# A change to a kernel

A Trainium2 kernel in raw Bass. Each change is traced through the code before it is run; then its result is given, and at the end why.

## The inputs

The reference program's inputs, by name, type and shape:

~~~text
L0_attn_X: float32 [4, 1024, 128]
L0_attn_Wq: float32 [128, 128]
L0_attn_bq: float32 [128]
L0_attn_Wk: float32 [128, 128]
L0_attn_bk: float32 [128]
L0_attn_Wv: float32 [128, 128]
L0_attn_bv: float32 [128]
L0_attn_Wo: float32 [128, 128]
L0_attn_bo: float32 [128]
L0_ffn_Wqkv: float32 [6, 128, 3072]
L0_ffn_q_scale: float32 [6, 64]
L0_ffn_k_scale: float32 [6, 64]
L0_ffn_Wo: float32 [6, 1024, 128]
L0_ffn_ln_g: float32 [6, 128]
L0_ffn_ln_b: float32 [6, 128]
L0_ffn_W1: float32 [6, 128, 682]
L0_ffn_b1: float32 [6, 682]
L0_ffn_W2: float32 [6, 341, 128]
L0_ffn_b2: float32 [6, 128]
L0_c: float32 [4, 128]
L0_wmod: float32 [128, 768]
~~~

## The kernel

This version passes the check below. Parts that the changes do not touch are left out, as marked.

~~~python
from contextlib import ExitStack
import numpy as np
import concourse.bass as bass
# ... lines 4 to 9 stand in the diff
P = 128
B, S, D = 4, 1024, 128
NT = S // P
H, DH = 16, 8
NL = 6
LH, LD = 16, 64
INNER = LH * LD
WIN = 32
# ... lines 18 to 20 left out
QB = 64
KB = QB + WIN
# ... lines 23 to 27 left out
GH = 4
NG = B * H // GH
VW = 32
class Count:
    def __init__(self, sem, per=1):
        self.sem, self.per = sem, per
    def at(self, n, k=None):
        k = self.per if k is None else k
        if isinstance(n, tuple):
            base, off = n
            return base * self.per + (self.per * off + k)
        return self.per * n + k
    def wait(self, engine, n, k=None):
        engine.wait_ge(self.sem, self.at(n, k))
def build(nc, ins, out):
    pe, act, dve, pool, sp = nc.tensor, nc.scalar, nc.vector, nc.gpsimd, nc.sync
    whole = ExitStack()
    def sb(ctx, name, shape, dt=F32):
        return ctx.enter_context(nc.sbuf_tensor(name, shape, dt))
    def ps(ctx, name, shape, dt=F32):
        return ctx.enter_context(nc.psum_tensor(name, shape, dt))
    def count(ctx, name, per=1):
        return Count(ctx.enter_context(nc.semaphore(name)), per)
    X = sb(whole, "X", [P, B, NT, D])
    ident = sb(whole, "ident", [P, P])
    ident_b = sb(whole, "ident_b", [P, P], BF16)
# ... lines 54 to 60 left out
    first = ExitStack()
# ... lines 62 to 65 left out
    rows = sb(first, "rows", [1, 2, D])
    with ExitStack() as c:
# ... lines 68 to 83 left out
        for dst, src in ((cT[:, :], ins["cT"]), (wmod[:, :], ins["wmod"]), (X[:, :, :, :], x_dram),
                         (woT[:, :], ins["woT"]), (rows[:, 0, :], ins["bv"]), (rows[:, 1, :], ins["bo"])):
# ... lines 86 to 95 left out
        def step(ins_):
            nonlocal n_v
            n_v += 1
            ins_.then_inc(s_v.sem, 1)
            dve.wait_ge(s_v.sem, n_v)
# ... lines 101 to 105 left out
        step(dve.tensor_tensor(out=sig[:, 0, :], in0=cT[:, :], in1=sig[:, 2, :], op=ALU.mult))
        pe.wait_ge(s_v.sem, n_v)
        pe.wait_ge(s_in.sem, 16 * 6)
        for j in range(6):
            mm = pe.matmul(p_mod[:, j, :], wmod[:, j * D:(j + 1) * D], sig[:, 0, :], start=True, stop=True)
# ... lines 111 to 116 left out
        step(dve.tensor_tensor(out=tmp[:, 0, :, :], in0=gates, in1=tmp[:, 0, :, :], op=ALU.max))
# ... lines 118 to 120 left out
        step(dve.tensor_tensor(out=gates, in0=tmp[:, 0, :, :], in1=tmp[:, 1, :, :], op=ALU.mult))
# ... lines 122 to 134 left out
    with ExitStack() as c:
# ... lines 136 to 161 left out
        for dst, src in ((wT[0][:, :], ins["wqT"]), (wT[1][:, :], ins["wkT"]), (wT[2][:, :], ins["wvT"]),
                         (bias[:, 0:1], ins["bq"]), (bias[:, 1:2], ins["bk"])):
# ... lines 164 to 194 left out
        def chunk(n, b, u, fresh):
# ... lines 196 to 199 left out
            for j in range(CT):
                mm = pe.transpose(p_t[:, u, j * P:(j + 1) * P], hn[:, u, j, :], ident[:, :])
# ... lines 202 to 213 left out
            for j in range(CT):
                pe.matmul(p_v[:, u, j, :], hT[:, u, j * P:(j + 1) * P], wT[2][:, :], start=True, stop=False)
                mm = pe.matmul(p_v[:, u, j, :], ones[0:1, :], rows[:, 0, :], start=False, stop=True)
# ... lines 217 to 253 left out
    with ExitStack() as c:
        QA = sb(c, "QA", [KROWS, 2, 2, GH, 512], BF16)
        KA = sb(c, "KA", [KROWS, 2, GH, S], BF16)
        VG = sb(c, "VG", [P, 2, NT, GH, VW])
        E = sb(c, "E", [P, 4, GH, 512])
# ... lines 259 to 265 left out
        p_o = ps(c, "p_o", [P, 2, 512])
        HU = 16
# ... lines 268 to 276 left out
        s_pv = count(c, "s_pv", 16)
# ... lines 278 to 289 left out
        def add(n, d):
            return (n[0], n[1] + d) if isinstance(n, tuple) else n + d
        def heads(hg):
            return slice(hg * GH, hg * GH + GH) if isinstance(hg, int) else bass.ds(hg * GH, GH)
        def load(n, b, hg, p, reuse):
            if reuse:
                s_st.wait(sp, add(n, -2))
            for i in range(NPART):
                for j in range(NPART):
# ... lines 299 to 304 left out
                    sp.dma_start(KA[r:r + DH, p, :, :], k[:, heads(hg), :]).then_inc(s_ld.sem, 16)
        def values(n, b, hg, p, reuse):
            if reuse:
# ... lines 308 to 324 stand in the diff
                              negate=True).then_inc(s_mr.sem, 1)
        def max_rows(n, p, qh, reuse):
            k = qh * (HU + 1) + HU
            slot = k % 2
            s_mr.wait(pe, n, k)
            pe.transpose(p_max[0:GH * 4, slot, 0:P], negmax[:, qh, :, :].rearrange("p c q -> p (c q)"),
                         ident[:, :]).then_inc(s_mx.sem, 1)
            s_mx.wait(dve, n, k + 1)
            dve.tensor_copy(nm[:, qh, :], p_max[0:GH * 4, slot, 0:P]).then_inc(s_mr.sem, 1)
            s_mr.wait(dve, n, k + 1)
            if reuse:
                s_md.wait(dve, add(n, -1), 32 * (qh + 1))
            dve.tensor_copy(nmb[:, qh, 0, :], nm[:, qh, :]).then_inc(s_mb.sem, 1)
            s_mb.wait(dve, n, 2 * qh + 1)
            dve.tensor_tensor(out=nmb[:, qh, 1, :], in0=nm[:, qh, :], in1=nmb[:, qh, 0, :],
                              op=ALU.subtract).then_inc(s_mb.sem, 1)
            s_mb.wait(sp, n, 2 * qh + 2)
            for j in range(2):
                sp.dma_start(QA[MROW + j:MROW + j + 1, p, qh, :, :],
                             nmb[:, qh, j, :]).then_inc(s_md.sem, 16)
        def score(n, p, s, c_, reuse):
            qh, kb = divmod(s, 8)
            i = 4 * s + c_
            if i >= 2:
                s_ex.wait(pe, n, i - 1)
            elif reuse:
                s_ex.wait(pe, add(n, -1), 64 + i - 1)
            if kb == 0 and c_ == 0:
                s_md.wait(pe, n, 32 * (qh + 1))
            pe.matmul(p_s[:, i % 2, :], KA[:, p, c_, kb * P:(kb + 1) * P], QA[:, p, qh, c_, :],
                      start=True, stop=True).then_inc(s_st.sem, 1)
            s_st.wait(act, n, i + 1)
            if c_ == 0 and (s >= 4 or reuse):
# ... lines 358 to 379 stand in the diff
            mm.then_inc(s_ot.sem, 1)
            s_ot.wait(dve, n, qh + 1)
            o = p_o[:, qh, :].rearrange("p (q c w) -> p q c w", q=4, w=VW)
            dve.reciprocal(rsum[:, qh, :, :], o[:, :, :, DH]).then_inc(s_rc.sem, 1)
            s_rc.wait(dve, n, qh + 1)
            a = AO[:, b, 4 * qh:4 * qh + 4, :].rearrange("p q (g c d) -> p q g c d", g=H // GH, d=DH)
            a = a[:, :, hg, :, :]
            dve.tensor_tensor(out=a, in0=o[:, :, :, 0:DH],
                              in1=rsum[:, qh, :, :].unsqueeze(3).broadcast_to([P, 4, GH, DH]),
                              op=ALU.mult).then_inc(s_ao.sem, 1)
        def group(n, p, at, nxt, prev, reuse):
            for s in range(16):
# ... lines 392 to 428 stand in the diff
        group(1, 1, where[1], where[2], where[0], True)
        with nc.Fori(1, NG // 2 - 1) as it:
            b0, hp = it // 2, it % 2
            g0 = (it * 2, 0)
            nb, nh = (it + 1) // 2, (it + 1) % 2
            pb, ph = (it - 1) // 2, (it - 1) % 2
            group(g0, 0, (b0, hp * 2), (b0, hp * 2 + 1), (pb, ph * 2 + 1), True)
            group((it * 2, 1), 1, (b0, hp * 2 + 1), (nb, nh * 2), (b0, hp * 2), True)
# ... lines 437 to 442 stand in the diff
        ao = sb(c, "ao", [P, B, D])
        aoT = sb(c, "aoT", [P, B, P])
        gated = sb(c, "gated", [P, B, D])
# ... lines 446 to 461 left out
        with nc.Fori(0, NT) as t:
# ... lines 463 to 465 left out
            for b in range(B):
                mm = pe.transpose(p_t[:, b, :], ao[:, b, :], ident[:, :])
# ... lines 468 to 471 left out
            for b in range(B):
                pe.matmul(p_w[:, b, :], aoT[:, b, :], woT[:, :], start=True, stop=False)
                mm = pe.matmul(p_w[:, b, :], ones[0:1, :], rows[:, 1, :], start=False, stop=True)
# ... lines 475 to 513 left out
    with ExitStack() as c:
# ... lines 515 to 518 left out
        for b in range(B):
            sp.dma_start(XM[:, b, :, :], x_mid[:, b, :, :]).then_inc(s_l.sem, 16)
        for b in range(B):
            dve.tensor_tensor(out=X[:, b, :, :], in0=X[:, b, :, :],
                              in1=gate_b[:, b, :].unsqueeze(1).broadcast_to([P, NT, D]),
                              op=ALU.mult).then_inc(s_f.sem, 1)
            dve.wait_ge(s_f.sem, 2 * b + 1)
            dve.wait_ge(s_l.sem, 16 * B)
            dve.tensor_tensor(out=X[:, b, :, :], in0=X[:, b, :, :], in1=XM[:, b, :, :],
                              op=ALU.add).then_inc(s_f.sem, 1)
            s_f.wait(sp, b)
            sp.dma_start(out_dram[:, b, :, :], X[:, b, :, :]).then_inc(s_out.sem, 16)
        sp.wait_ge(s_out.sem, 16 * B)
    whole.close()
# ... lines 533 to 539 stand in the diff
    W2 = sb(c, "W2", [P, len(CH), D])
    b1 = sb(c, "b1", [P, 2, len(CH)])
    b2 = sb(c, "b2", [1, D])
# ... lines 543 to 561 stand in the diff
    V = sb(c, "V", [KB, 2, INNER])
    ET = sb(c, "ET", [KB, LH, P])
    OT = sb(c, "OT", [P, LH // 2, P])
    x1 = sb(c, "x1", [P, B, D])
    FS = sb(c, "FS", [P, B, P + 1])
    fx = sb(c, "fx", [P, B, D])
# ... lines 568 to 593 stand in the diff
            (qks[:, par, 1, :, hf:LD], ins["qk_scale"][l, :, 0:hf].partition_broadcast(P)),
            (Wo[:, par, 0:4, :], ins["Wo"][l, 0:4 * P].rearrange("(a p) n -> p a n", p=P)),
            (Wo[:, par, 4:8, :], ins["Wo"][l, 4 * P:8 * P].rearrange("(a p) n -> p a n", p=P)),
        ):
            sp.dma_start(dst, src).then_inc(s_wa.sem, 16)
    def load_ff(l):
        for dst, src in (
            (W1[:, :], ins["W1"][l]),
            (W2[:, 0:2, :], ins["W2"][l, 0:2 * P].rearrange("(a p) n -> p a n", p=P)),
            (W2[0:FF - 2 * P, 2, :], ins["W2"][l, 2 * P:FF]),
            *((b1[0:w, :, i], ins["b1"][l].rearrange("(i f) -> f i", i=2)[lo:lo + w]) for i, (lo, w) in enumerate(CH)),
            (b2[:, :], ins["b2"][l].unsqueeze(0)),
            (ln[:, 0:1], ins["ln_g"][l].unsqueeze(1)),
            (ln[:, 1:2], ins["ln_b"][l].unsqueeze(1)),
        ):
            with nc.allow_non_contiguous_dma("small columns"):
                sp.dma_start(dst, src).then_inc(s_wf.sem, 16)
    class At:
        def __init__(self, u, first=False):
            self.u, self.first = u, first
            self.tile = u * B
            self.t, self.t_prev, self.t_next = u % NT, (u + NT - 1) % NT, (u + 1) % NT
            self.layer, self.par = u // NT, u // NT % 2
# ... lines 617 to 622 stand in the diff
    def wait_once(e, name, base, d, k):
        k = s[name].per if k is None else k
        if waited.get((e.engine, name), (-99, 0)) >= (d, k):
            return
        waited[e.engine, name] = (d, k)
        s[name].wait(e, (base, d), k)
    def wait(e, name, at, d, k=None):
        if not (at.first and d < 0):
            wait_once(e, name, at.tile, d, k)
    def waitf(e, name, at, k=None, d=-1):
        wait_once(e, name, at.u, d, k)
    def inc(i, name, n=1):
        return i.then_inc(s[name].sem, n)
    class Ring:
        def __init__(self):
            self.n, self.last = 0, [None] * NR
        def take(self, at):
            r = self.n % NR
            self.n += 1
            if self.last[r]:
# ... lines 643 to 645 left out
                else:
                    waitf(pe, name, at, k, d)
            self.last[r] = None
            return r
        def read(self, r, name, d, k, kind="tile"):
            self.last[r] = (kind, name, d, k)
        def next_step(self):
            self.last = [x and (x[0], x[1], x[2] - (B if x[0] == "tile" else 1), x[3]) for x in self.last]
    ring = Ring()
    hc = D // 2
    def read_input(at, t, prev):
# ... lines 657 to 691 stand in the diff
        return a.rearrange("p (i h e) -> p i h e", i=2, e=LD)
    def square(at, d):
        wait(act, "qke", at, d)
        wait(act, "ss", at, d - 1, 1)
        inc(act.activation(SQ[:, :], QK[:, :], ACT.Square), "sq")
    def rotate_cos(at, d):
        wait(dve, "qke", at, d)
        wait(dve, "tq", at, d - 2)
        waitf(dve, "tab", at, d=0)
        inc(dve.tensor_tensor(out=view_qk(T1[:, d % 2, :]), in0=view_qk(QK[:, :]),
                              in1=tab[:, 0].unsqueeze(2).broadcast_to([P, 2, LH, LD]), op=ALU.mult), "t1")
    def rotate_sin(at, d):
        p, hf = d % 2, LD // 2
        q, t2 = view_qk(QK[:, :]), view_qk(T2[:, :])
        wait(dve, "ad", at, d - 1)
# ... lines 707 to 712 left out
        inc(pool.tensor_tensor(out=T1[:, p, :], in0=T1[:, p, :], in1=T2[:, :], op=ALU.add), "ad")
    def norms(at, d):
        p = d % 2
        wait(dve, "sq", at, d)
        inc(dve.reduce_sum(ss[:, p, :], SQ[:, :].rearrange("p (h e) -> p h e", e=LD), axis=AX.X), "ss")
        wait(dve, "ss", at, d, 1)
        inc(dve.tensor_scalar_max(ss[:, p, :], ss[:, p, :], 1e-24), "ss")
        wait(pool, "ss", at, d, 2)
        inc(pool.tensor_tensor(out=rn[:, p, :], in0=ss[:, p, :], in1=power[:, :], op=ALU.pow), "pw")
    def normalise(at, d):
        p = d % 2
        wait(dve, "ad", at, d)
        wait(dve, "pw", at, d)
        t1 = T1[:, p, :].rearrange("p (h e) -> p h e", e=LD)
        inc(dve.tensor_tensor(out=t1, in0=t1, in1=rn[:, p, :].unsqueeze(2).broadcast_to([P, 2 * LH, LD]),
                              op=ALU.mult), "no")
# ... lines 729 to 735 stand in the diff
        wait(pe, "no", at, d)
        for j in range(4):
            r = ring.take(at)
            for i in range(4):
                mm = pe.transpose(R[:, r, i * P:(i + 1) * P], T1[:, p, (4 * j + i) * P:(4 * j + i + 1) * P], ident[:, :])
            inc(mm, "tq")
# ... lines 742 to 752 stand in the diff
        wait(pe, "kh", at, d)
# ... lines 754 to 767 stand in the diff
        m = mx[:, p, 8 * hf:8 * hf + 8].rearrange("p (a j) -> p a j", a=2)
        e = E[:, p, 8 * hf:8 * hf + 8, :].rearrange("p (a j) k -> p a j k", a=2)
        wait(dve, "s", at, d, hf + 1)
        inc(dve.reduce_max(m, view, axis=AX.X), "mx")
        wait(dve, "mx", at, d, hf + 1)
        if hf == 0:
            wait(dve, "pt", at, d - 2)
        inc(dve.tensor_tensor(out=e, in0=view, in1=m.unsqueeze(3).broadcast_to([P, 2, 4, KB]),
                              op=ALU.subtract), "sub")
    def exponentials(at, d, hf):
        wait(act, "sub", at, d, hf + 1)
        e = E[:, d % 2, 8 * hf:8 * hf + 8, :]
        inc(act.activation(e, e, ACT.Exp), "ex")
    def divide(at, d):
        p = d % 2
        wait(dve, "ex", at, d)
        inc(dve.reduce_sum(sm[:, p, 0, :], E[:, p, :, :], axis=AX.X), "sum")
        wait(dve, "sum", at, d)
        wait(dve, "pn", at, d - 2)
        inc(dve.reciprocal(sm[:, p, 1, :], sm[:, p, 0, :]), "rc")
        wait(pool, "rc", at, d)
        inc(pool.tensor_tensor(out=E[:, p, :, :], in0=E[:, p, :, :],
                               in1=sm[:, p, 1, :].unsqueeze(2).broadcast_to([P, LH, KB]), op=ALU.mult), "pn")
    def project_v(at, d):
        b = d % B
# ... lines 793 to 801 stand in the diff
    def transpose_e(at, d):
        p = d % 2
        wait(pe, "pn", at, d)
        for j in range(4):
            r = ring.take(at)
            for i in range(4):
                mm = pe.transpose(R[0:KB, r, i * P:(i + 1) * P], E[:, p, 4 * j + i, :], ident[:, :])
            inc(mm, "pt")
            wait(act, "pt", at, d, j + 1)
            inc(act.activation(ET[:, 4 * j:4 * j + 4, :], R[0:KB, r, :].rearrange("p (i n) -> p i n", i=4),
# ... lines 812 to 818 stand in the diff
            r = ring.take(at)
            for j in range(4):
                pair = 4 * hf + j
                for g in range(2):
                    for par in range(2):
                        mm = pe.matmul(R[par * LD:(par + 1) * LD, r, j * P + g * QB:j * P + (g + 1) * QB],
                                       V[:, g, (2 * pair + par) * LD:(2 * pair + par + 1) * LD],
                                       ET[:, 8 * hf + 4 * par + j, g * QB:(g + 1) * QB], start=True, stop=True,
                                       skip_group_check=True)
            inc(mm, "pv")
            wait(act, "pv", at, d, hf + 1)
# ... lines 830 to 835 stand in the diff
            mm = pe.matmul(R[:, r, 0:D], OT[:, pair, :], Wo[:, at.parity(d), pair, :], start=(pair == 0),
                           stop=(pair == LH // 2 - 1))
        inc(mm, "wo")
        wait(dve, "wo", at, d)
        t = at.time(d)
        inc(dve.tensor_tensor(out=x1[:, b, :], in0=R[:, r, 0:D], in1=X[:, b, t, :], op=ALU.add), "x1")
# ... lines 842 to 918 stand in the diff
                pe.matmul(R[:, r, b * P:(b + 1) * P], HH[0:w, i, b * P:(b + 1) * P], W2[0:w, i, :],
# ... lines 920 to 1014 stand in the diff
    for e in (pool, dve, act, pe):
        e.wait_ge(s_one.sem, 6)
    for e in (pe, dve):
# ... lines 1018 to 1035 stand in the diff
            sp.wait_ge(s["f5"].sem, s["f5"].at(l * NT - 1))
# ... lines 1037 to 1048 stand in the diff
    f32 = np.float32
    half = np.arange(0, LD, 2, dtype=f32)
    inv = (f32(1.0) / np.power(f32(10000.0), half / f32(LD))).astype(f32)
    t = np.arange(S, dtype=f32)
# ... lines 1053 to 1062 left out
        q_k.append(np.stack([cos * scale, sin * sign * scale]))
    r = np.stack(q_k, 2)
    rope = np.ascontiguousarray(r.reshape(2, NT, P, 2, LD).transpose(2, 1, 0, 3, 4)).astype(f32)
    q = np.arange(P)
# ... lines 1067 to 1077 stand in the diff
    a = {k: np.asarray(v) for k, v in inputs.items()}
    rope, mask = tables()
    arrays = {
        "X": a["L0_attn_X"], "wqT": a["L0_attn_Wq"].T, "wkT": a["L0_attn_Wk"].T, "wvT": a["L0_attn_Wv"].T,
# ... lines 1082 to 1091 left out
    ins = {k: nc.dram_tensor(f"in_{k}", v.shape, mybir.dt.from_np(v.dtype), kind="ExternalInput").ap()
# ... lines 1093 to 1097 left out
~~~

## The check

Each version is built for the chip and then run in the instruction-level simulator with its race detector on. The run must end, and the outputs must be finite and agree with the reference within bounds. A version can fail by a data race, a semaphore race, a deadlock, NaN or inf, wrong values, a read of memory that it has not written, or a refusal by the build. The simulator fills memory that was never written with NaN and refuses most reads of bytes that still belong to an earlier tile.

## Change 1, to the kernel above

~~~diff
--- before.py
+++ after.py
@@ -4,6 +4,7 @@
 from concourse import mybir
 F32 = mybir.dt.float32
 BF16 = mybir.dt.bfloat16
+F32R = mybir.dt.float32r
 ALU = mybir.AluOpType
 ACT = mybir.ActivationFunctionType
 AX = mybir.AxisListType
@@ -308,17 +309,19 @@
                 s_pv.wait(pool, add(n, -2))
             pool.tensor_copy(VG[:, p, :, :, 0:DH + 1], VA[:, b, :, heads(hg), :]).then_inc(s_vg.sem, 1)
         unit_log = {}
-        def max_unit(n, p, qh, i, reuse):
+        def max_unit(n, p, qh, i, reuse, halves=(0, 1)):
             k = qh * (HU + 1) + i
             c_, qt = divmod(i, 4)
-            if reuse or k >= 2:
+            if 0 in halves and (reuse or k >= 2):
                 s_mr.wait(pe, n if k >= 2 else add(n, -1), k - 1 if k >= 2 else 2 * HU + 2 + k - 1)
             if i == 0 and qh == 0:
                 s_ld.wait(pe, n)
             slot = k % 2
-            for j in range(2):
+            for j in halves:
                 mm = pe.matmul(p_max[:, slot, j * 512:(j + 1) * 512], QA[0:NPROD, p, qh, c_, qt * P:(qt + 1) * P],
                                KA[0:NPROD, p, c_, j * 512:(j + 1) * 512], start=True, stop=True)
+            if 1 not in halves:
+                return
             mm.then_inc(s_mx.sem, 1)
             s_mx.wait(dve, n, k + 1)
             dve.tensor_reduce(negmax[:, qh, c_, qt:qt + 1], p_max[:, slot, :], axis=AX.X, op=ALU.max,
@@ -358,22 +361,30 @@
                 s_pv.wait(act, n if s >= 4 else add(n, -1), s - 3 if s >= 4 else s + 13)
             act.activation(E[:, s % 4, c_, :], p_s[:, i % 2, :], ACT.Exp, scale=DH ** -0.5)\
                 .then_inc(s_ex.sem, 1)
-        def weigh(n, p, s, reuse):
+        def weigh(n, p, s, reuse, halves=(0, 1)):
             qh, kb = divmod(s, 8)
+            if kb == 0:
+                if 0 not in halves:
+                    return
+                lo, hi = 0, 512
+            else:
+                lo, hi = 256 * halves[0], 256 * (halves[-1] + 1)
             s_ex.wait(pe, n, 4 * s + 4)
             if s == 0:
                 s_vg.wait(pe, n)
             if kb == 0 and reuse:
                 s_ao.wait(pe, add(n, -1), qh + 1)
             for c_ in range(GH):
-                mm = pe.matmul(p_o[c_ * VW:(c_ + 1) * VW, qh, :], VG[:, p, kb, c_, :], E[:, s % 4, c_, :],
+                mm = pe.matmul(p_o[c_ * VW:(c_ + 1) * VW, qh, lo:hi], VG[:, p, kb, c_, :], E[:, s % 4, c_, lo:hi],
                                start=(kb == 0), stop=(kb == 7), skip_group_check=True)
-            mm.then_inc(s_pv.sem, 1)
-        def result(n, b, hg, qh, reuse):
+            if hi == 512:
+                mm.then_inc(s_pv.sem, 1)
+        def result_copy(n, qh, reuse):
             s_pv.wait(dve, n, 8 * (qh + 1))
             if reuse:
                 s_ot.wait(dve, add(n, -1), qh + 1)
             dve.tensor_copy(OE[:, qh, :], p_o[:, qh, :]).then_inc(s_oe.sem, 1)
+        def result(n, b, hg, qh, reuse):
             s_oe.wait(pe, n, qh + 1)
             for qt in range(4):
                 mm = pe.transpose(p_o[:, qh, qt * P:(qt + 1) * P], OE[:, qh, qt * P:(qt + 1) * P], ident[:, :])
@@ -392,37 +403,46 @@
                 if s == 0 and nxt:
                     load(add(n, 1), *nxt, 1 - p, reuse)
                     values(add(n, 1), *nxt, 1 - p, reuse)
+                if s < 6:
+                    units = [(n, p, 1, 4 + 2 * s + i, True) for i in range(2)]
+                elif s < 14:
+                    units = nxt and [(add(n, 1), 1 - p, 0, 2 * (s - 6) + i, True) for i in range(2)]
+                else:
+                    units = nxt and [(add(n, 1), 1 - p, 1, 2 * (s - 14) + i, True) for i in range(2)]
+                w = (n, p, s - 1, reuse) if s > 0 else prev and (add(n, -1), 1 - p, 15, True)
                 score(n, p, s, 0, reuse)
+                if units and s % 8 != 6:
+                    max_unit(*units[0])
                 score(n, p, s, 1, reuse)
-                if s > 0:
-                    weigh(n, p, s - 1, reuse)
-                elif prev:
-                    weigh(add(n, -1), 1 - p, 15, True)
+                if w:
+                    weigh(*w, halves=(0,))
+                if s == 6:
+                    max_rows(n, p, 1, reuse)
+                if s == 14 and nxt:
+                    max_rows(add(n, 1), 1 - p, 0, True)
+                score(n, p, s, 2, reuse)
+                if units:
+                    max_unit(*units[0 if s % 8 == 6 else 1])
+                score(n, p, s, 3, reuse)
+                if w:
+                    weigh(*w, halves=(1,))
+                if units and s % 8 == 6:
+                    max_unit(*units[1])
                 if s == 2 and prev:
+                    result_copy(add(n, -1), 1, True)
+                if s == 3 and prev:
                     result(add(n, -1), *prev, 1, True)
                 if s == 10:
+                    result_copy(n, 0, reuse)
+                if s == 11:
                     result(n, *at, 0, reuse)
-                score(n, p, s, 2, reuse)
-                units = []
-                if s < 6:
-                    lo, hi = HU * s // 6, HU * (s + 1) // 6
-                    units = [(n, p, 1, i, reuse or True) for i in range(lo, hi)]
-                elif s < 14 and nxt:
-                    units = [(add(n, 1), 1 - p, 0, i, True) for i in range(2 * (s - 6), 2 * (s - 6) + 2)]
-                for u in units[:1]:
-                    max_unit(*u)
-                score(n, p, s, 3, reuse)
-                for u in units[1:]:
-                    max_unit(*u)
-                if s == 5:
-                    max_rows(n, p, 1, reuse)
-                if s == 13 and nxt:
-                    max_rows(add(n, 1), 1 - p, 0, True)
         load(0, 0, 0, 0, False)
         values(0, 0, 0, 0, False)
         for i in range(HU):
             max_unit(0, 0, 0, i, False)
         max_rows(0, 0, 0, False)
+        for i in range(4):
+            max_unit(0, 0, 1, i, False)
         HG = H // GH
         where = [(g // HG, g % HG) for g in range(NG)]
         group(0, 0, where[0], where[1], None, False)
@@ -437,6 +457,7 @@
         group(NG - 2, 0, where[-2], where[-1], where[-3], True)
         group(NG - 1, 1, where[-1], None, where[-2], True)
         weigh(NG - 1, 1, 15, True)
+        result_copy(NG - 1, 1, True)
         result(NG - 1, *where[-1], 1, True)
         nc.all_engine_barrier()
     with ExitStack() as c:
@@ -533,7 +554,9 @@
 def layers(nc, ins, X, ident, ident_b, ones, spare, sb, ps, count):
     pe, act, dve, pool, sp = nc.tensor, nc.scalar, nc.vector, nc.gpsimd, nc.sync
     c = ExitStack()
-    Wqkv = sb(c, "Wqkv", [P, 2, 3 * INNER])
+    Wqkv = sb(c, "Wqkv", [P, 2, 2, 3 * INNER], F32R)
+    share = 3 * INNER // NT
+    Wraw = sb(c, "Wraw", [P, share])
     Wo = sb(c, "Wo", [P, 2, LH // 2, D])
     qks = sb(c, "qks", [P, 2, 2, 2, LD])
     W1 = sb(c, "W1", [P, 2 * FF])
@@ -543,19 +566,20 @@
     ln = sb(c, "ln", [P, 2])
     rope = sb(c, "rope", [P, NT, 2, 2, LD])
     tab = sb(c, "tab", [P, 2, 2, LD])
-    mask = sb(c, "mask", [P, NT, 4 * KB], BF16)
+    mask = sb(c, "mask", [P, 2, 4 * KB], BF16)
     power = sb(c, "power3", [P, 2 * LH])
     begun = sb(c, "begun", [P, NT])
     xin = sb(c, "xin", [P, B, D])
-    XS = sb(c, "XS", [P, B, WIN + P + 1])
+    XS = sb(c, "XS", [P, B, 2, WIN + P + 1], F32R)
     QK = sb(c, "QK", [P, 2 * INNER])
     SQ = sb(c, "SQ", [P, 2 * INNER])
     T1 = sb(c, "T1", [P, 2, 2 * INNER])
     T2 = sb(c, "T2", [P, 2 * INNER])
     ss = sb(c, "ss", [P, 2, 2 * LH])
     rn = sb(c, "rn", [P, 2, 2 * LH])
-    qT = sb(c, "qT", [P, 2, LH // 2, P])
-    kT = sb(c, "kT", [P, B, LH // 2, WIN + P])
+    qT = sb(c, "qT", [P, LH // 2, P])
+    kT = sb(c, "kT", [P, LH // 2, WIN + P])
+    kH = sb(c, "kH", [P, B, LH // 2, WIN])
     E = sb(c, "Ew", [P, 2, LH, KB])
     mx = sb(c, "mx", [P, 2, LH])
     sm = sb(c, "sm", [P, 2, 2, LH])
@@ -568,26 +592,26 @@
     fst = sb(c, "fst", [P, B, 6])
     fmv = sb(c, "fmv", [P, B, 2])
     frs = sb(c, "frs", [P, B])
-    fn = sb(c, "fn", [P, B, D])
     fnT = sb(c, "fnT", [P, B * P])
     G = sb(c, "G", [P, 2, B * P])
     HH = sb(c, "HH", [P, len(CH), B * P])
     NR = 4
     R = ps(c, "R", [P, NR, 512])
     PS = ps(c, "PS", [P, 4, 512])
-    names = dict(xi=1, tab=1, xT=1, hal=1, xs=2, qk=4, qke=4, sq=1, t1=1, t2=1, ss=2, pw=1, ad=1, no=1,
-                 tq=4, kh=1, te=4, s=2, mx=2, sub=2, ex=2, sum=1, rc=1, pn=1, vp=4, ve=4, pt=4, pe=4,
+    names = dict(xi=1, tab=1, wsp=2, xT=1, hal=1, xs=2, xl=2, qk=4, qke=4, sq=1, t1=1, t2=1, ss=2, pw=1, ad=1, no=1,
+                 tq=4, kh=1, te=6, s=2, mx=2, sub=2, ex=2, sum=1, rc=1, pn=1, vp=4, ve=4, pt=4, pe=4,
                  pv=2, oe=2, wo=1, x1=2, f1=1, fc=1, f1e=2, f2=1, f2e=1, fst=3, frs=1, fn=1, f3=1, f3e=1,
                  ff=6, g=3, hh=3, f5=1, fx=1)
     s = {k: count(c, "l_" + k, per) for k, per in names.items()}
-    s_wa = count(c, "l_wa", 16 * 7)
+    s_wa = count(c, "l_wa", 16 * 6)
+    s_wr = count(c, "l_wr", 16)
     s_wf = count(c, "l_wf", 16 * 9)
     s_c = count(c, "l_c", 16 * 2)
     s_one = count(c, "l_one")
+    s_w0 = count(c, "l_w0", 16 + 2)
     def load_attention(l, par):
         hf = LD // 2
         for dst, src in (
-            (Wqkv[:, par, :], ins["Wqkv"][l]),
             (qks[:, par, 0, 0, :], ins["q_scale"][l].partition_broadcast(P)),
             (qks[:, par, 0, 1, :], ins["k_scale"][l].partition_broadcast(P)),
             (qks[:, par, 1, :, 0:hf], ins["qk_scale"][l, :, hf:LD].partition_broadcast(P)),
@@ -617,6 +641,10 @@
             self.par_prev = ((u + NT - 1) // NT + 1) % 2
         def time(self, d):
             return self.t if d >= 0 else self.t_prev
+        def later(self, d):
+            return (self.time(d) + NT - 1) // NT
+        def before(self, d):
+            return (self.u + NT + d) % NT
         def parity(self, d):
             return self.par if d >= 0 else self.par_prev
     waited = {}
@@ -657,35 +685,53 @@
         if prev is not None:
             wait(dve, "xT", at, prev)
         inc(dve.tensor_scalar_mul(xin[:, :, :], X[:, :, t, :], 1.0), "xi")
-    def step_start(at):
-        s_wa.wait(pe, (at.layer, 0))
-        s_wa.wait(dve, (at.layer, 0))
+    def rotary_table(at):
         wait(dve, "t2", at, -1)
         inc(dve.tensor_tensor(out=tab[:, :, :, :], in0=rope[:, at.t, :, :, :], in1=qks[:, at.par, :, :, :],
                               op=ALU.mult), "tab")
+    def halo_x(at, d, t):
+        b = d % B
+        wait(dve, "vp", at, d - B)
+        wait(dve, "xl", at, d - B)
+        inc(dve.tensor_scalar(XS[:, b, :, 0:WIN + 1], XS[:, b, :, P:P + WIN + 1].bitcast(F32), begun[:, bass.ds(t, 1)], None,
+                              ALU.mult), "hal")
     def input_T(at, d):
         b = d % B
         r = ring.take(at)
-        waitf(pe, "xi", at, d=0)
+        waitf(pe, "xi", at, d=d // B)
         inc(pe.transpose(R[:, r, 0:P], xin[:, b, :], ident[:, :]), "xT")
-        wait(dve, "vp", at, d - B)
-        inc(dve.tensor_scalar(XS[:, b, 0:WIN + 1], XS[:, b, P:P + WIN + 1], begun[:, bass.ds(at.t, 1)], None,
-                              ALU.mult), "hal")
         wait(act, "hal", at, d)
         wait(act, "xT", at, d)
-        inc(act.activation(XS[0:hc, b, WIN:WIN + P], R[0:hc, r, 0:P], ACT.Copy), "xs")
-        inc(act.activation(XS[hc:D, b, WIN + 1:WIN + 1 + P], R[hc:D, r, 0:P], ACT.Copy), "xs")
-        ring.read(r, "xs", d, 2)
+        shifted = ((slice(0, hc), WIN), (slice(hc, D), WIN + 1))
+        for c_, o in shifted:
+            inc(act.activation(XS[c_, b, 0, o:o + P], R[c_, r, 0:P], ACT.Copy), "xs")
+        wait(dve, "xs", at, d)
+        for c_, o in shifted:
+            inc(dve.tensor_tensor(out=XS[c_, b, 1, o:o + P], in0=R[c_, r, 0:P],
+                                  in1=XS[c_, b, 0, o:o + P].bitcast(F32), op=ALU.subtract), "xl")
+        ring.read(r, "xl", d, 2)
+    def project(at, d, rows, bank, tokens, cols):
+        for n, (i, j) in enumerate(((0, 0), (0, 1), (1, 0))):
+            mm = pe.matmul(R[0:rows, bank, :], XS[:, d % B, i, tokens:tokens + rows],
+                           Wqkv[:, at.parity(d), j, cols:cols + 512], start=(n == 0), stop=(n == 2))
+        return mm
+    def split_next(at):
+        cols = bass.ds(at.t * share, share)
+        part = [Wqkv[:, (at.layer + 1) % 2, j, cols] for j in range(2)]
+        s_wr.wait(dve, (at.u, 0))
+        inc(dve.tensor_scalar_mul(part[0], Wraw[:, :], 1.0), "wsp")
+        waitf(dve, "wsp", at, 1, 0)
+        inc(dve.tensor_tensor(out=part[1], in0=Wraw[:, :], in1=part[0].bitcast(F32), op=ALU.subtract), "wsp")
     def project_qk(at, d, js):
         b = d % B
-        wait(pe, "xs", at, d)
+        wait(pe, "xl", at, d)
         for j in js:
             r = ring.take(at)
-            inc(pe.matmul(R[:, r, :], XS[:, b, WIN:WIN + P], Wqkv[:, at.par, j * 512:(j + 1) * 512],
-                          start=True, stop=True), "qk")
+            inc(project(at, d, P, r, WIN, j * 512), "qk")
             wait(act, "qk", at, d, j + 1)
             if j == 0:
                 wait(act, "t2", at, d - 1)
+                wait(act, "sq", at, d - 1)
             inc(act.activation(QK[:, j * 512:(j + 1) * 512], R[:, r, :], ACT.Copy), "qke")
             ring.read(r, "qke", d, j + 1)
     def view_qk(a):
@@ -729,7 +775,8 @@
     def halo_k(at, d):
         b = d % B
         wait(dve, "s", at, d - 1)
-        inc(dve.tensor_scalar(kT[:, b, :, 0:WIN], kT[:, b, :, P:P + WIN], begun[:, bass.ds(at.time(d), 1)], None,
+        wait(dve, "te", at, d - B)
+        inc(dve.tensor_scalar(kT[:, :, 0:WIN], kH[:, b, :, :], begun[:, bass.ds(at.time(d), 1)], None,
                               ALU.mult), "kh")
     def transpose_qk(at, d):
         b, p = d % B, d % 2
@@ -742,11 +789,14 @@
             wait(act, "tq", at, d, j + 1)
             src = R[:, r, :].rearrange("p (i n) -> p i n", i=4)
             if j < 2:
-                inc(act.activation(qT[:, p, 4 * j:4 * j + 4, :], src, ACT.Copy), "te")
+                inc(act.activation(qT[:, 4 * j:4 * j + 4, :], src, ACT.Copy), "te")
+                ring.read(r, "te", d, j + 1)
             else:
                 wait(act, "kh", at, d)
-                inc(act.activation(kT[:, b, 4 * j - 8:4 * j - 4, WIN:WIN + P], src, ACT.Copy), "te")
-            ring.read(r, "te", d, j + 1)
+                h = slice(4 * j - 8, 4 * j - 4)
+                inc(act.activation(kT[:, h, WIN:WIN + P], src, ACT.Copy), "te")
+                inc(act.activation(kH[:, b, h, :], src[:, :, P - WIN:P], ACT.Copy), "te")
+                ring.read(r, "te", d, 2 * j)
     def scores(at, d, hf):
         b, p = d % B, d % 2
         wait(pe, "te", at, d)
@@ -754,14 +804,14 @@
         wait(pe, "sub", at, d - 1, hf + 1)
         for par in range(2):
             bank, o = 2 * hf + par, par * LD
-            pe.matmul(PS[:, bank, 0:4 * KB], ident_b[:, :], mask[:, at.time(d), :], start=True, stop=False,
+            pe.matmul(PS[:, bank, 0:4 * KB], ident_b[:, :], mask[:, at.later(d), :], start=True, stop=False,
                       skip_group_check=True)
             for g in range(2):
                 for j in range(4):
                     pair = 4 * hf + j
                     mm = pe.matmul(PS[g * QB:(g + 1) * QB, bank, j * KB:(j + 1) * KB],
-                                   qT[o:o + LD, p, pair, g * QB:(g + 1) * QB],
-                                   kT[o:o + LD, b, pair, g * QB:g * QB + KB],
+                                   qT[o:o + LD, pair, g * QB:(g + 1) * QB],
+                                   kT[o:o + LD, pair, g * QB:g * QB + KB],
                                    start=False, stop=True, skip_group_check=True)
         inc(mm, "s")
         view = PS[:, 2 * hf:2 * hf + 2, 0:4 * KB].rearrange("p a (j k) -> p a j k", k=KB)
@@ -793,9 +843,7 @@
         for j in range(4):
             g, half = divmod(j, 2)
             r = ring.take(at)
-            inc(pe.matmul(R[0:KB, r, :], XS[:, b, g * QB:g * QB + KB],
-                          Wqkv[:, at.parity(d), 2 * INNER + half * 512:2 * INNER + (half + 1) * 512],
-                          start=True, stop=True), "vp")
+            inc(project(at, d, KB, r, g * QB, 2 * INNER + half * 512), "vp")
             wait(act, "vp", at, d, j + 1)
             inc(act.activation(V[:, g, half * 512:(half + 1) * 512], R[0:KB, r, :], ACT.Copy), "ve")
             ring.read(r, "ve", d, j + 1)
@@ -812,7 +860,6 @@
                                ACT.Copy), "pe")
             ring.read(r, "pe", d, j + 1)
     def attend(at, d):
-        b = d % B
         wait(pe, "ve", at, d)
         for hf in range(2):
             wait(pe, "pe", at, d, 2 * hf + 2)
@@ -830,6 +877,8 @@
             inc(act.activation(OT[:, 4 * hf:4 * hf + 4, :], R[:, r, :].rearrange("p (j n) -> p j n", j=4),
                                ACT.Copy), "oe")
             ring.read(r, "oe", d, hf + 1)
+    def output(at, d):
+        b = d % B
         r = ring.take(at)
         for pair in range(LH // 2):
             wait(pe, "oe", at, d, pair // 4 + 1)
@@ -842,77 +891,86 @@
         ring.read(r, "x1", d, 1)
         wait(dve, "x1", at, d, 1)
         inc(dve.tensor_scalar_mul(X[:, b, t, :], x1[:, b, :], 1.0), "x1")
-    def ff_shift(at):
+    def ff_carry(at, d):
+        if type(at.u) is not int or at.u + d > 0:
+            waitf(dve, "f2", at, None, d - 1)
+            waitf(dve, "f1e", at, None, d - 1)
+        inc(dve.tensor_scalar(FS[hc:D, :, 0:1], FS[hc:D, :, P:P + 1], begun[hc:D, bass.ds(at.before(d), 1)], None,
+                              ALU.mult), "fc")
+    def ff_shift(at, d):
         r = ring.take(at)
-        wait(pe, "x1", at, -1, 2)
+        wait(pe, "x1", at, B * d + B - 1, 2)
         for b in range(B):
             mm = pe.transpose(R[:, r, b * P:(b + 1) * P], x1[:, b, :], ident[:, :])
         inc(mm, "f1")
-        waitf(dve, "f1", at)
-        inc(dve.tensor_scalar(FS[hc:D, :, 0:1], FS[hc:D, :, P:P + 1], begun[hc:D, bass.ds(at.t_prev, 1)], None,
-                              ALU.mult), "fc")
-        waitf(act, "fc", at)
-        waitf(act, "f1", at)
+        waitf(act, "fc", at, None, d)
+        waitf(act, "f1", at, None, d)
         src = R[:, r, :].rearrange("p (b n) -> p b n", b=B)
         inc(act.activation(FS[0:hc, :, 0:P], src[0:hc], ACT.Copy), "f1e")
         inc(act.activation(FS[hc:D, :, 1:P + 1], src[hc:D], ACT.Copy), "f1e")
-        ring.read(r, "f1e", -1, 2, "step")
-    def ff_stats(at):
-        waitf(pe, "f1e", at)
-        waitf(pe, "fc", at)
+        ring.read(r, "f1e", d, 2, "step")
+    def ff_stats(at, d):
+        waitf(pe, "f1e", at, None, d)
+        waitf(pe, "fc", at, None, d)
         r = ring.take(at)
         for b in range(B):
             mm = pe.transpose(R[:, r, b * P:(b + 1) * P], FS[:, b, 0:P], ident[:, :])
         inc(mm, "f2")
-        waitf(dve, "f2", at)
+        waitf(dve, "f2", at, None, d)
         inc(dve.tensor_copy(fx[:, :, :], R[:, r, :].rearrange("p (b n) -> p b n", b=B)), "f2e")
-        ring.read(r, "f2e", -1, 1, "step")
-        waitf(dve, "f2e", at)
+        ring.read(r, "f2e", d, 1, "step")
+        waitf(dve, "f2e", at, None, d)
         for b in range(B):
             i = dve.bn_stats(fst[:, b, :], fx[:, b, :])
         inc(i, "fst")
-        waitf(dve, "fst", at, 1)
+        waitf(dve, "fst", at, 1, d)
         dve.memset(spare[:, :], 0.0)
         for b in range(B):
             i = dve.bn_aggr(fmv[:, b, :], fst[:, b, :])
         inc(i, "fst")
-        waitf(dve, "fst", at, 2)
+        waitf(dve, "fst", at, 2, d)
         inc(dve.tensor_scalar_add(fmv[:, :, 1:2], fmv[:, :, 1:2], LN_EPS), "fst")
-        waitf(pool, "fst", at, 3)
+        waitf(pool, "fst", at, 3, d)
         inc(pool.tensor_tensor(out=frs[:, :], in0=fmv[:, :, 1], in1=power[:, 0:B], op=ALU.pow), "frs")
-    def ff_norm(at):
-        waitf(dve, "frs", at)
+    def ff_scale(at, d):
+        waitf(dve, "frs", at, None, d)
         for b in range(B):
-            i = dve.tensor_scalar(fn[:, b, :], fx[:, b, :], fmv[:, b, 0:1], frs[:, b:b + 1],
+            i = dve.tensor_scalar(fx[:, b, :], fx[:, b, :], fmv[:, b, 0:1], frs[:, b:b + 1],
                                   ALU.subtract, ALU.mult)
         inc(i, "fn")
-        waitf(pe, "fn", at)
+    def ff_norm(at, d):
+        for e in (pe, act, dve):
+            if isinstance(at.u, int):
+                s_wf.wait(e, (at.u + d) // NT)
+            else:
+                s_wf.wait(e, ((at.u + (NT + d)) // NT, -1))
+        waitf(pe, "fn", at, None, d)
         r = ring.take(at)
         for b in range(B):
-            mm = pe.transpose(R[:, r, b * P:(b + 1) * P], fn[:, b, :], ident[:, :])
+            mm = pe.transpose(R[:, r, b * P:(b + 1) * P], fx[:, b, :], ident[:, :])
         inc(mm, "f3")
-        waitf(act, "f3", at)
+        waitf(act, "f3", at, None, d)
         inc(act.activation(fnT[:, :], R[:, r, :], ACT.Identity, bias=ln[:, 1:2], scale=ln[:, 0:1]), "f3e")
-        ring.read(r, "f3e", -1, 1, "step")
-    def ff_up(at):
-        waitf(pe, "f3e", at)
+        ring.read(r, "f3e", d, 1, "step")
+    def ff_up(at, d):
+        waitf(pe, "f3e", at, None, d)
         for i, (lo, w) in enumerate(CH):
             rg = ring.take(at)
             inc(pe.matmul(R[0:w, rg, :], W1[:, FF + lo:FF + lo + w], fnT[:, :], start=True, stop=True), "ff")
             ra = ring.take(at)
             inc(pe.matmul(R[0:w, ra, :], W1[:, lo:lo + w], fnT[:, :], start=True, stop=True), "ff")
-            waitf(act, "ff", at, 2 * i + 1)
+            waitf(act, "ff", at, 2 * i + 1, d)
             if i > 1:
-                waitf(act, "hh", at, i - 1)
+                waitf(act, "hh", at, i - 1, d)
             inc(act.activation(G[0:w, i % 2, :], R[0:w, rg, :], ACT.Gelu, bias=b1[0:w, 1, i:i + 1]), "g")
-            ring.read(rg, "g", -1, i + 1, "step")
-            waitf(dve, "ff", at, 2 * i + 2)
-            waitf(dve, "g", at, i + 1)
+            ring.read(rg, "g", d, i + 1, "step")
+            waitf(dve, "ff", at, 2 * i + 2, d)
+            waitf(dve, "g", at, i + 1, d)
             inc(dve.scalar_tensor_tensor(HH[0:w, i, :], R[0:w, ra, :], b1[0:w, 0, i:i + 1], G[0:w, i % 2, :],
                                          ALU.add, ALU.mult), "hh")
-            ring.read(ra, "hh", -1, i + 1, "step")
-    def ff_down(at):
-        waitf(pe, "hh", at)
+            ring.read(ra, "hh", d, i + 1, "step")
+    def ff_down(at, d):
+        waitf(pe, "hh", at, None, d)
         r = ring.take(at)
         for b in range(B):
             for i, (lo, w) in enumerate(CH):
@@ -920,95 +978,107 @@
                           start=(i == 0), stop=False)
             mm = pe.matmul(R[:, r, b * P:(b + 1) * P], ones[0:1, :], b2[:, :], start=False, stop=True)
         inc(mm, "f5")
-        waitf(dve, "f5", at)
-        xt = X[:, :, at.t_prev, :]
+        waitf(dve, "f5", at, None, d)
+        xt = X[:, :, at.before(d), :]
         inc(dve.tensor_tensor(out=xt, in0=xt, in1=R[:, r, :].rearrange("p (b n) -> p b n", b=B),
                               op=ALU.add), "fx")
-        ring.read(r, "fx", -1, 1, "step")
+        ring.read(r, "fx", d, 1, "step")
         ring.n += 2
-    def step(at, new=True, slots=B, ff=True):
+    def step(at, new=True, slots=B, ff=2):
         waited.clear()
-        if new:
-            step_start(at)
         for d in range(slots):
             mid = (d >= 2 or not at.first) and (new or d < 2)
+            after = (d >= 1 or not at.first) and (new or d < 1)
             old = (d >= 3 or not at.first) and (new or d < 3)
-            f = ff and d == 3
-            if new:
-                input_T(at, d)
-                if d == B - 1:
-                    read_input(at, at.t_next, d)
-            else:
-                ring.n += 1
-            if new and (d > 0 or not at.first):
-                normalise(at, d - 1)
-            elif not new and d == 0:
-                normalise(at, d - 1)
-            if mid:
-                halo_k(at, d - 2)
-                transpose_qk(at, d - 2)
-            else:
-                ring.n += 4
-            if f:
-                if isinstance(at.u, int):
-                    s_wf.wait(pe, (at.u - 1) // NT)
-                    s_wf.wait(act, (at.u - 1) // NT)
-                    s_wf.wait(dve, (at.u - 1) // NT)
-                else:
-                    for e in (pe, act, dve):
-                        s_wf.wait(e, ((at.u + (NT - 1)) // NT, -1))
-                ff_shift(at)
+            def feed_forward(slot, part, before, banks=1):
+                if d == slot:
+                    if ff >= before:
+                        part(at, -before)
+                    else:
+                        ring.n += banks
+            if new and d == B - 1:
+                read_input(at, at.t_next, d)
             if old:
                 project_v(at, d - 3)
             else:
                 ring.n += 4
-            if f:
-                ff_stats(at)
+            feed_forward(3, ff_shift, 1)
+            feed_forward(0, ff_norm, 2)
+            feed_forward(1, ff_up, 2, 6)
+            if mid:
+                scores(at, d - 2, 0)
+            feed_forward(3, ff_stats, 1)
+            if mid:
+                scores(at, d - 2, 1)
+                exponentials(at, d - 2, 0)
+            if after:
+                normalise(at, d - 1)
+            if new and d == 0:
+                for e in (pe, dve):
+                    s_wa.wait(e, (at.layer, 0))
+                if not at.first:
+                    waitf(pe, "wsp", at, None, -1)
+            if new:
+                project_qk(at, d, (0, 1))
+            else:
+                ring.n += 2
+            if mid:
+                exponentials(at, d - 2, 1)
+                divide(at, d - 2)
+            if new:
+                project_qk(at, d, (2,))
+            else:
+                ring.n += 1
             if old:
                 transpose_e(at, d - 3)
             else:
                 ring.n += 4
-            if mid:
-                scores(at, d - 2, 0)
-                scores(at, d - 2, 1)
-                exponentials(at, d - 2, 0)
-            if f:
-                ff_norm(at)
-            if new:
-                project_qk(at, d, (0, 1))
-            if mid:
-                exponentials(at, d - 2, 1)
-            if f:
-                ff_up(at)
-            if new:
-                project_qk(at, d, (2,))
-            if f:
-                ff_down(at)
+            if after:
+                halo_k(at, d - 1)
+            feed_forward(2, ff_down, 2, 3)
             if new:
                 project_qk(at, d, (3,))
-                square(at, d)
+                if d == 0:
+                    rotary_table(at)
                 rotate_cos(at, d)
             else:
-                ring.n += 4
-            if mid:
-                divide(at, d - 2)
+                ring.n += 1
             if new:
                 rotate_sin(at, d)
-                norms(at, d)
+                square(at, d)
+            feed_forward(3, ff_scale, 1, 0)
             if old:
                 attend(at, d - 3)
             else:
-                ring.n += 3
+                ring.n += 2
+            if after:
+                transpose_qk(at, d - 1)
+            else:
+                ring.n += 4
+            if new:
+                halo_x(at, d + 1, at.t if d < B - 1 else at.t_next)
+                input_T(at, d + 1)
+            else:
+                ring.n += 1
+            if old:
+                output(at, d - 3)
+            else:
+                ring.n += 1
+            feed_forward(2, ff_carry, 1, 0)
+            if new:
+                norms(at, d)
+            if new and d == B - 1:
+                split_next(at)
         ring.next_step()
     sp.dma_start(rope[:, :, :, :, :], ins["rope"]).then_inc(s_c.sem, 16)
     sp.dma_start(mask[:, :, :], ins["mask"]).then_inc(s_c.sem, 16)
+    first_w = T1[:, :, :].rearrange("p a n -> p (a n)")[:, 0:3 * INNER]
+    sp.dma_start(first_w, ins["Wqkv"][0]).then_inc(s_w0.sem, 16)
     load_attention(0, 0)
     load_ff(0)
-    s_wa.wait(sp, 0)
-    load_attention(1, 1)
     pool.memset(power[:, :], -0.5).then_inc(s_one.sem, 1)
-    pool.memset(XS[:, :, :], 0.0).then_inc(s_one.sem, 1)
-    pool.memset(kT[:, :, :, P:P + WIN], 0.0).then_inc(s_one.sem, 1)
+    pool.memset(XS[:, :, :, :], 0.0).then_inc(s_one.sem, 1)
+    pool.memset(kH[:, :, :, :], 0.0).then_inc(s_one.sem, 1)
     pool.memset(FS[:, :, :], 0.0).then_inc(s_one.sem, 1)
     pool.memset(begun[:, 0:1], 0.0).then_inc(s_one.sem, 1)
     pool.memset(begun[:, 1:NT], 1.0).then_inc(s_one.sem, 1)
@@ -1018,18 +1088,26 @@
         s_c.wait(e, 0)
     steps = NL * NT
     read_input(At(0, True), 0, None)
-    step(At(0, True), ff=False)
+    s_w0.wait(dve, 0, 16)
+    dve.tensor_scalar_mul(Wqkv[:, 0, 0, :], first_w, 1.0).then_inc(s_w0.sem, 1)
+    s_w0.wait(dve, 0, 17)
+    dve.tensor_tensor(out=Wqkv[:, 0, 1, :], in0=first_w, in1=Wqkv[:, 0, 0, :].bitcast(F32),
+                      op=ALU.subtract).then_inc(s_w0.sem, 1)
+    for e in (pe, dve):
+        s_w0.wait(e, 0)
+    halo_x(At(0, True), 0, 0)
+    input_T(At(0, True), 0)
+    step(At(0, True), ff=0)
+    step(At(1), ff=1)
     start = (ring.n % NR, list(ring.last))
-    with nc.Fori(1, steps, engines=[e.engine for e in (pe, act, dve, pool)]) as u:
+    with nc.Fori(2, steps, engines=[e.engine for e in (pe, act, dve, pool)]) as u:
         step(At(u))
         assert start == (ring.n % NR, ring.last), (start, ring.n % NR, ring.last)
     end = At(steps)
-    step(end, new=False, slots=3, ff=False)
+    step(end, new=False, slots=3)
     ring.last = [x and (x[0], x[1], x[2] + (B if x[0] == "tile" else 1), x[3]) for x in ring.last]
-    for e in (pe, act, dve):
-        s_wf.wait(e, NL - 1)
-    for f in (ff_shift, ff_stats, ff_norm, ff_up, ff_down):
-        f(end)
+    for part in (ff_shift, ff_stats, ff_scale, ff_norm, ff_up, ff_down):
+        part(end, -1)
     def reload_ff(l):
         wait_at = (l * NT, -1)
         if isinstance(l, int):
@@ -1037,12 +1115,36 @@
         else:
             s["f5"].wait(sp, wait_at)
         load_ff(l)
-    with nc.Fori(1, NL - 1, engines=[sp.engine]) as l:
-        reload_ff(l)
-        s["wo"].wait(sp, (l * (NT * B), -1))
+    def load_share(l, t, following):
+        u = l * NT + t
+        if isinstance(u, int):
+            if u > 0:
+                s["wsp"].wait(sp, u - 1)
+        else:
+            s["wsp"].wait(sp, (u, -1))
+        cols = slice(t * share, (t + 1) * share) if isinstance(t, int) else bass.ds(t * share, share)
+        sp.dma_start(Wraw[:, :], ins["Wqkv"][following][:, cols]).then_inc(s_wr.sem, 16)
+    def reload(l, following):
+        load_share(l, 0, following)
+        if isinstance(l, int):
+            if l > 0:
+                sp.wait_ge(s["wo"].sem, s["wo"].at(l * NT * B - 1))
+        else:
+            s["wo"].wait(sp, (l * (NT * B), -1))
         s_wa.wait(sp, (l, 0))
-        load_attention(l + 1, (l + 1) % 2)
-    reload_ff(NL - 1)
+        if not (isinstance(l, int) and l == last):
+            load_attention(following, (l + 1) % 2)
+        load_share(l, 1, following)
+        if not (isinstance(l, int) and l == 0):
+            reload_ff(l)
+        with nc.Fori(2, NT, engines=[sp.engine]) as t:
+            load_share(l, t, following)
+    last = NL - 1
+    reload(0, 1)
+    with nc.Fori(1, last, engines=[sp.engine]) as l:
+        reload(l, l + 1)
+    reload(last, 0)
+    s_wr.wait(sp, NL * NT - 1)
     nc.all_engine_barrier()
     c.close()
 def tables():
@@ -1067,11 +1169,11 @@
     k = np.arange(KB)
     i = q[:, None] % QB
     ok = (k[None, :] >= i) & (k[None, :] <= i + WIN)
-    m = np.zeros((P, NT, 4, KB), f32)
+    m = np.zeros((P, 2, 4, KB), f32)
     m[~np.broadcast_to(ok[:, None, None, :], m.shape)] = MASKED
     pad = (q[:, None] < QB) & (k[None, :] < WIN)
     m[:, 0][np.broadcast_to(pad[:, None, :], (P, 4, KB))] = MASKED
-    return rope, m.reshape(P, NT, 4 * KB)
+    return rope, m.reshape(P, 2, 4 * KB)
 def kernel(**inputs):
     import concourse.bacc as bacc
     from concourse.bass_utils import run_bass_kernel_spmd
~~~

### Trace

Step 1. Hunks in order.
- F32R is named.
- `max_unit` takes `halves`, on p_max slots and s_mr/s_mx.
- `weigh` takes `halves`, on p_o columns, E and s_pv.
- `result_copy` is split from `result` (OE, s_oe).
- `group` reorders max units, rows, weighs and results; four prologue units are added.
- `Wqkv` becomes [P,2,2,3072] F32R, and Wraw is added. mask shrinks to 2, XS gets a lo part, qT and kT become single, kH is new, fn goes.
- Counts change: wsp=2, xl=2, te=6, s_wa 6 DMAs, s_wr, s_w0.
- `later` and `before` are added. The table, halo, input and projection are rewritten, with `split_next`.
- te, scores, attend/output, the ff parts with `d`, the step order, prologue, epilogue, sp reload and mask table all change.

Step 2. Max units. `k = qh * (HU + 1) + i`, slot k%2. Group n issues qh=1 units 4+2s..5+2s for s=0..5, that is 4..15. Units 0..3 come from the prologue or from s=14,15 of the group before. At s=6 `max_rows(n,p,1)` has k=33; only then come n+1's units 0 and 1, because `s % 8 != 6` holds unit 0 back. Unit 0 waits s_mr of n at 33 (k=32 in slot 0 reduced). Unit 1 waits 34, which is the copy in max_rows. At s=14 rows k=16 precede k=17,18. The 34 increments per n stay in order. The score at s=8 waits `32 * (qh + 1)` = 64, issued at s=6.

Is negmax[:,1] overwritten at s=14 before its transpose? `s_mx.wait(dve, n, k + 1)` in max_rows put DVE behind that transpose at s=6. Not reachable.

Step 3. Weigh. With kb=0, halves (0,) writes 0:512 and (1,) returns. With kb>0, halves (0,) writes 0:256 and (1,) 256:512, with s_pv only at `hi == 512`. That is one increment per s, 16 per group. The start=True write at kb=0 covers all 512 columns, so both halves accumulate on set bits. Act at s=4 wants s_pv 1: weigh(0) ran in iteration 1. At s=3 it wants 16 of n-1, given at s=0. Both are earlier in program order.

Step 4. Results. `result_copy(n,0)` at s=10 follows weigh(7), issued at s=8. `result` at s=11 waits s_oe, and qh=0 of n+1 waits s_ao 1. For qh=1 the copy is at s=2 and the result at s=3; weigh(8) runs at s=9 and waits s_ao of n-1 at 2. The tail calls copy before result. Counts hold.

Step 5. Space, in bytes per partition.
- Wqkv 49152, Wraw 1536, Wo 8192, qks 2048; W1 about 2728 if FF is near 341, W2 1536, b1/b2/ln 544: 65736.
- rope 8192, tab 1024, mask 1536, power and begun 160, xin 2048, XS 5152: 83848.
- QK, SQ, T2 8192 each, T1 16384, ss and rn 512: 125320.
- qT 4096, kT 5120, kH 4096, E 12288, mx and sm 384: 151304.
- V 8192, ET 8192, OT 4096, x1 2048, FS 2064, fx 2048, fst/fmv/frs 144, fnT 2048, G 4096, HH 6144: 190376.
- X 16384 and the identities 768: 207528.

The SBUF page of the Trainium skill gives about 208 KiB usable. That leaves about 5,300 for the unseen ones, spare and a gate of perhaps 2048. FF and those tensors are left out; the printed sum fits.

Step 6. XS. `halo_x(at, d+1)` waits vp and xl at d+1-4. For d+1=4 in slot 3 this is tile 0, whose project_v opens slot 3. For d+1=1 it is -3, opened in slot 0. qk matmuls precede vp on PE. The lo copy reads XS hi after `wait(dve, "xs", at, d)`, PSUM first and SBUF second, both from partition 0 or both from 64. Act reads the bank, then DVE, so no collision. `project_qk` waits xl, which follows hal and xs. Column 160 of rows 0:hc is memset, with six s_one increments still counted (power, XS, kH, FS, begun twice). xin: `xi` at `d // B`=1 for d=4 is given by read_input earlier in slot 3, which waits xT 3 from slot 2.

Step 7. F32R operands. Wqkv is written by DVE multiply and subtract; XS by Act, DVE and a Pool memset. All feed `project` as F32R on both sides with F32 PSUM output, and F32 views are taken by bitcast. hi·hi, hi·lo and lo·hi go in one group of start, middle, stop. The Trainium skill does not say more on float32r memsets; no printed line breaks a stated rule.

Step 8. qT and kT are now single. Does te of tile d-1 overwrite scores of d-2? In slot d, scores(d-2) precede transpose_qk(d-1) on PE, and Act waits tq. The TensorE page of the Trainium skill has matmuls completing in program order, so tq implies those scores finished. kT's halo waits `s` at d-2 and te columns wait kh. kH[b] is read after te d-B and rewritten after kh. te: 1+1+2+2=6, and `ring.read(r, "te", d, 2 * j)` gives 4 and 6. At u=1, d=-5 yields 4·6-5·6+6=0: met.

Step 9. QK: Act's next write waits t2 and sq of d-1; square(d-1) is earlier. SQ waits ss d-1 count 1, from norms ending the previous slot. T1[p] waits tq d-2, given in slot d-1. E[p] waits pt two tiles back, one slot earlier. V, ET and OT are overwritten only after vp, pt or pv of a later tile, which PE finishes after their reads. Each wait names something earlier in program order, so these queues form no cycle.

Step 10. Feed forward. Per step u: norm, up and down treat u-2 in slots 0,1,2; carry, shift, stats and scale treat u-1 in slots 2,3. fx: f3 of u-2 in slot 0 precedes f2 in slot 3 on PE, and DVE waits f2 before refilling. In-place scale waits frs. FS carry waits f2 and f1e of d-1, skipped when u+d=0; f1e waits fc. x1[0] is rewritten after wo, which PE issues after f1. G and fnT are rewritten after f3, itself after f5. At the end, ff_carry(end,-1) runs in slot 2, then the six parts with -1.

Step 11. Ring. A slot takes 4+2+1+4+1+2+4+1+1=20; ff adds 1, 6, 3, 2. That is 92 per step, divisible by 4, and skipped parts add the same numbers. The last four takes come from slot 3 parts common to steps 1 and u, so the assert holds.

Step 12. Weights. split_next at u writes parity layer+1, columns 384t. At u=8l these are q columns last read in step 8l-1; v columns of the old layer, read in slots 0..2 of 8l, are written from t=5. PE waits wsp of u-1 before project_qk. SP: share u waits wsp 2u; attention l+1 waits wo of tile 32l-1 (step 8l slot 2); ff l waits f5 of step 8l-1 (step 8l+1 slot 2), needed at 8l+2. 48 loads meet 48 splits. s_w0 runs 16, 17, 18, with DVE adding only after 16. s_wf: u=8l+2 gives (8l+8)//8-1 = l. No cycle found.

Step 13. Mask: (0+7)//8=0, otherwise 1; row 0 has the padding. Correct.

Step 14. No fault survives. The riskiest access is the Act write of single-buffered qT, closed by `wait(act, "tq", at, d, j + 1)` behind in-order scores. What remains open is the space total's unseen tensors and float32r checks in the builder. A pass is the forecast.

Verdict before the run: it passes the check (chance of passing: 77 in 100).

### Result

The version was refused by the build.

~~~text
AssertionError: memset: ap has dtype dt.float32r, which MEMSET cannot write (the compiler back end fails NEFF generation with NCC_IXCG864, an ISA check); memset a float32 bitcast of the access pattern instead, ap.bitcast(dt.float32), which fills it with the constant's float32 bits (a float32r matmul truncates the low 12 mantissa bits of whatever the tile holds)
  line 1197, in kernel: build(nc, ins, out)
  line 534, in build: layers(nc, ins, X, ident, ident_b, ones, spare, sb, ps, count)
  line 1080, in layers: pool.memset(XS[:, :, :, :], 0.0).then_inc(s_one.sem, 1)
~~~

## Trying a fix

The message says that MEMSET cannot write an access pattern of dtype float32r and asks for a float32 bitcast. Change 1 declares `XS = sb(c, "XS", [P, B, 2, WIN + P + 1], F32R)`, where the kernel before it gave no dtype and so took float32. The start-up line 1080, `pool.memset(XS[:, :, :, :], 0.0)`, passes that tensor unconverted, so the build stops before anything runs. The declaration set the fault off. It must stay float32r for the matmuls in `project`. A repair can give the memset a float32 view of the same bytes, which leaves zeros in them. `Wqkv` is the only other float32r tensor printed, and copies and subtractions fill it, not a memset. The printed memsets of `power`, `kH`, `FS`, `begun` and `spare` need no such view.

~~~diff
--- before.py
+++ after.py
@@ -1078,5 +1078,5 @@
     load_ff(0)
     pool.memset(power[:, :], -0.5).then_inc(s_one.sem, 1)
-    pool.memset(XS[:, :, :, :], 0.0).then_inc(s_one.sem, 1)
+    pool.memset(XS[:, :, :, :].bitcast(F32), 0.0).then_inc(s_one.sem, 1)
     pool.memset(kH[:, :, :, :], 0.0).then_inc(s_one.sem, 1)
     pool.memset(FS[:, :, :], 0.0).then_inc(s_one.sem, 1)
~~~

The memset then writes float32 over the same bytes, and both dtypes take 4 bytes, so shape, space and the six `s_one` increments stay as they were. Zero has the same bits either way. The patch adds no wait. What remains is a fault that the early stop hid: another float32r rule for the matmul operands or writers, the space of left-out tensors, or a race in the new step order. The trace found none of these, so a pass is likelier. Chance of passing: 77 in 100.

The patched version passed the check.

The run confirms that the float32 view removes the refusal and that no other fault the check looks for remains; the patched version was not run on a chip. The patch cures the fault for the check. It adds no order and gives up nothing of the change, since `XS` stays float32r for the matmuls in `project`. No other printed place needs mending.

## Why change 1 failed

The rule that decides the case comes from the build's message: a memset may not take a float32r operand and needs a float32 view of it. Before the change `XS` took the default `dt=F32` of `sb`, so the plain memset was legal. The change gave the call a fourth index but kept its operand unconverted.

On a chip. The build refuses this version, so no program exists and nothing reaches a chip.

The trace in hindsight. Step 7 went wrong. It named "a Pool memset" among the writers of the float32r XS, then closed with "no printed line breaks a stated rule." That takes the absence of a known rule for permission: whether a memset accepts the dtype was never tested. Step 6 leaned on the same line ("Column 160 of rows 0:hc is memset") and counted its increment among six, a count that the patched version keeps.

The printed code held the contrast. The retyped `XS` and its retained memset stand in one diff, and that memset is the only printed one on a float32r tile; every other printed write of Wqkv or XS is made by a computing instruction. Step 7 itself had noted that float32 views are taken by `bitcast`, as the printed float32 reads of both tensors do. Step 14 was false where it said "No fault survives". It left "float32r checks in the builder" open, yet ranked the write of qT as the riskiest access.

The byte total of step 5 (207528), the ring count of step 11 (92) and the semaphore sums of steps 8 and 12 recount correctly. The run of the patched version showed no second fault.

To carry over. When a tile's dtype changes to float32r, list every instruction that writes it, initial memsets included, and check that each may write that dtype: MEMSET may not, and needs a float32 bitcast or another writer.
